# A change to a kernel

A Trainium2 kernel in raw Bass. Each change is traced through the code before it is run; then its result is given, and at the end why.

## The inputs

From the reference program:

~~~python
kernel_name = 'mk_adaln_attn_ffn_d1_seqx_r4_2ea6de'
~~~

The reference program's inputs, by name, type and shape:

~~~text
x: float32 [8, 256, 1024]
itok_B_0_23: int32 [8]
itok_B_3_7: int32 [8]
L0_cond_W: float32 [1024, 1024]
L0_cond_b: float32 [1024]
L0_cond_lora_As: float32 [32, 1024, 16]
L0_cond_lora_Bs: float32 [32, 16, 1024]
L0_attn_w_q: float32 [1024, 1024]
L0_attn_w_k: float32 [1024, 256]
L0_attn_w_v: float32 [1024, 256]
L0_attn_w_o: float32 [1024, 1024]
L0_cond2_weight: float32 [8, 1024, 1024]
L0_ffn_router_w: float32 [4, 1024]
L0_ffn_A: float32 [4, 16, 1024]
L0_ffn_B: float32 [4, 1024, 16]
~~~

## The kernel

This version passes the check below. Parts that the changes do not touch are left out, as marked.

~~~python
from contextlib import ExitStack
import numpy as np
import concourse.bass as bass
from concourse import mybir
P = 128
B, T, D = 8, 256, 1024
KT = D // P
H, G, HD = 32, 8, 32
HG = H // G
NKV = G * HD
NQKV = D + 2 * NKV
R = 16
LORA_SCALE = 2.0
E = 4
ER = E * R
EC = ER + E
FFN_SCALE = 4.0
T2 = 2 * T
PAIRS = B // 2
# ... lines 20 to 25 left out
AX = mybir.AxisListType
BLOCKS = ["k0", "q0", "q1", "q2", "q3", "k1", "q4", "q5", "q6", "q7", "v0", "v1"]
NB = len(BLOCKS)
CHUNKS = 3
CB = NB // CHUNKS
VB = BLOCKS.index("v0")
# ... lines 32 to 36 left out
def f(ap):
    return ap.bitcast(F32)
BASE = 16512
SMALL = BASE
WQ = SMALL + 1024
VW = WQ + VB * 2 * D * 4
E0 = WQ + NB * 2 * D * 4
R0 = E0 + KT * 4 * R * 4
R1 = R0 + 32768
R2 = R1 + 19968
# ... lines 47 to 49 left out
    def at(name, shape, dt, offset):
        return nc.alloc_sbuf_tensor_at(name, shape, dt, offset=offset)
    return at
def fold_stage(nc, sem, at, ctx, wq, v_hi, v_lo, id_sb, idx_sb, ones, W, Wqkv, bias, lora_BT, ident, idx, idx2_sb, idx2,
# ... lines 54 to 66 left out
    psF = ctx.enter_context(nc.psum_tensor("psF", [P, 8, 512], F32))
# ... lines 68 to 282 left out
SEQ_READ = [u for u in SEQ if u[0] != "r"]
NR = len(SEQ_READ)
SEQ_QK = [u for u in SEQ if u[0] in "qk"]
STEPS = 2 * G
N = PAIRS * STEPS
LAST = N - STEPS
# ... lines 289 to 293 left out
        u, _, ks = w.lstrip("+").partition(":")
        first, end = (int(v) for v in ks.split("-")) if ks else (0, KT)
# ... lines 296 to 307 left out
def attend_stage(nc, sem, at, ctx, wq, v_hi, v_lo, id_sb, idx_sb, ones, nmax, nmax_parts, before, ahead, xT, lora_A, b_scratch,
# ... lines 309 to 327 left out
    psP = ctx.enter_context(nc.psum_tensor("psP", [P, 2, 512], F32))
    psS = ctx.enter_context(nc.psum_tensor("psS", [P, 2, 512], F32))
    psT = ctx.enter_context(nc.psum_tensor("psT", [P, 2, 512], F32))
    psO = ctx.enter_context(nc.psum_tensor("psO", [P, 2, T], F32))
    psM = ctx.enter_context(nc.psum_tensor("psM", [P, 512], F32))
    x_landed = [sem(f"x_landed{k}") for k in range(KT)]
    x_hi_done, x_lo_done, x_used = sem("x_hi_done"), sem("x_lo_done"), sem("x_used")
    a_landed, a_hi_done, a_lo_done = sem("a_landed"), sem("a_hi_done"), sem("a_lo_done")
    filled, b_landed = sem("filled"), sem("b_landed")
    proj_done, proj_act, proj_dve = sem("proj_done"), sem("proj_act"), sem("proj_dve")
# ... lines 338 to 349 left out
    st.proj_done, st.proj_act, st.proj_dve, st.s_max = proj_done, proj_act, proj_dve, s_max
    st.exp_done, st.pv_done, st.o_copied, st.o_stored = exp_done, pv_done, o_copied, o_stored
    st.rden_stored, st.x_used = rden_stored, x_used
# ... lines 353 to 368 left out
    def invert(dve, p):
        dve.wait_ge(den_landed, 16 * (p + 1))
        if p:
            dve.wait_ge(rden_stored, 16 * p)
        dve.reciprocal(rden_sb[:], den_sb[:]).then_inc(rden_done, 1)
    def store_rden(sp, p):
        sp.wait_ge(rden_done, p + 1)
        sp.dma_start(pair_rows(rden_scratch, p), rden_sb[:]).then_inc(rden_stored, 16)
    def load_x(sp, p, k):
        if p:
            sp.wait_ge(x_used, KT * (p - 1) + k + 1)
        elif k < KT - 1:
            sp.wait_ge(before.w_used, k + 1)
        else:
            sp.wait_ge(before.tile_done, CHUNKS * KT)
        sp.dma_start(both(x_raw[:, k, 1]), xT[2 * p:2 * p + 2, :, k].rearrange("b p t -> p b t")).then_inc(x_landed[k], 16)
# ... lines 385 to 543 left out
        def step(n):
            p, s = n // STEPS, n % STEPS
            more = n < N and p + 1 < PAIRS
            for unit_ in soon(n, 0):
                if unit_[1][0] == "v" or unit_[1] == "q0":
                    evacuate(*unit_)
            if 1 <= n <= N:
                act.wait_ge(turned, n)
                nc.scalar.activation(nmax_rows[:, (n - 1) % 2], psM[0:16, 0:P], ACT.Copy).then_inc(rows_done, 1)
            if 2 <= n <= N + 1:
                exp(n - 2, 0)
                exp(n - 2, 1)
            if n >= 3:
                copy_o(n - 3)
            for unit_ in soon(n, 0):
                if unit_[1][0] != "v" and unit_[1] != "q0":
                    evacuate(*unit_)
            for unit_ in soon(n, 1):
                evacuate(*unit_)
            if more:
                for k in X_HI.get((s, 0), ()):
                    split_x_hi(act, p + 1, k)
            if 2 <= n <= N + 1:
                exp(n - 2, 2)
                exp(n - 2, 3)
            if more and s == 8:
                split_a_hi(act, p + 1)
            for unit_ in late(n):
                evacuate(*unit_)
            if more:
                for k in X_HI.get((s, 1), ()):
                    split_x_hi(act, p + 1, k)
            ahead.scalar(act, n)
# ... lines 577 to 625 left out
        def step(n):
            p, s = n // STEPS, n % STEPS
            more = n < N and p + 1 < PAIRS
            if n < N:
                maxima(n, 0)
                maxima(n, 1)
            if more:
                for k in X_LO.get((s, 0), ()):
                    split_x_lo(dve, p + 1, k)
            for unit_ in late(n - 1) if n else [(0, "q1")]:
                evacuate(*unit_)
            for unit_ in soon(n, 0):
                if unit_[1] != "q0":
                    evacuate(*unit_)
            ahead.vector(dve, n, 0)
            if n < N:
                maxima(n, 2)
                maxima(n, 3)
                split_maxima(n)
            if p and n < N and s == 6:
                invert(dve, p - 1)
            if more and s == 8:
                split_a_lo(dve, p + 1)
            if more:
                for k in X_LO.get((s, 1), ()):
                    split_x_lo(dve, p + 1, k)
            for unit_ in soon(n, 0):
                if unit_[1] == "q0":
                    evacuate(*unit_)
            for unit_ in soon(n, 1):
                evacuate(*unit_)
            ahead.vector(dve, n, 1)
# ... lines 658 to 662 left out
    def tensor(pe):
# ... lines 664 to 674 left out
        def turn_rows(p):
            free(p, "t")
            pe.wait_ge(proj_dve, read_unit(p, "v3") + 1)
            for t in range(TILES):
                mm = pe.transpose(psP[0:32, bank(p, "t"), t * P:(t + 1) * P],
# ... lines 680 to 685 left out
        def project(p, u, first, end):
# ... lines 687 to 690 left out
            for k in range(first, end):
                for n_, (w, part) in enumerate(((0, 0), (0, 1), (1, 0))):
                    mm = pe.matmul(out, wq[:, i, w, k * P:(k + 1) * P], x[:, k, part],
# ... lines 694 to 700 left out
        def project_v(p, t, first, end):
# ... lines 702 to 709 left out
            for k in range(first, end):
# ... lines 711 to 716 left out
                mm = pe.matmul(out[:, c * V0:c * V0 + NKV], x[:, k, 0, toks], v_lo[:, k], start=False, stop=(k == KT - 1),
# ... lines 718 to 720 left out
        def low_rank_v(p, c):
            free(p, f"r{c}")
            for t in range(2):
                toks = slice(c * T + t * P, c * T + (t + 1) * P)
                mm = pe.matmul(psP[:, bank(p, f"r{c}"), t * NKV:(t + 1) * NKV], u_stack[:, toks],
# ... lines 726 to 740 left out
        def scores(n, i):
            p, g, c, slot = where(n)
            hp, qt = i // 2, i % 2
            if i == 0:
# ... lines 745 to 747 left out
                pe.wait_ge(q_dup[slot], 16 * ((G * p + g) // QS + 1))
# ... lines 749 to 752 left out
            for j in range(2):
                mm = pe.matmul(psS[:, i % 2, j * T:(j + 1) * T], q_stack[0:96, slot, c, 2 * hp + j, qt * P:(qt + 1) * P],
                               k_stack[0:96, c, g], start=True, stop=True)
            mm.then_inc(s_done, 1)
# ... lines 757 to 766 left out
        def outputs(n):
# ... lines 768 to 778 left out
            for h in range(HG):
                mm = pe.matmul(psO[HD * h:HD * h + HD, 1], ones[:], p_sum[:, h * T:(h + 1) * T], start=True, stop=True)
            mm.then_inc(pv_done, 1)
        def turn(n):
# ... lines 783 to 785 left out
            pe.transpose(psM[0:16, 0:P], f(nmax_parts[:, n % 2]), id_sb[:]).then_inc(turned, 1)
        def step(n):
            if n < N:
                scores(n, 0)
                scores(n, 1)
            run_work(n, 0)
            if n >= 3:
                outputs(n - 3)
            if 1 <= n <= N:
                turn(n - 1)
            if 2 <= n <= N + 1:
                scores_t(n - 2, 0)
                scores_t(n - 2, 1)
            if n < N:
                scores(n, 2)
                scores(n, 3)
            run_work(n, 1)
            if 2 <= n <= N + 1:
                scores_t(n - 2, 2)
                scores_t(n - 2, 3)
        for u in ("v0", "v1", "v2", "v3", "t", "k0", "q0", "q1"):
            start_unit(0, u, 0, KT)
        for n in range(N + 3):
            step(n)
    st.ahead_sync, st.ahead_scalar, st.ahead_vector = ahead_sync, ahead_scalar, ahead_vector
    st.sync, st.gpsimd, st.scalar, st.vector, st.tensor = sync, gpsimd, scalar, vector, tensor
    st.load_den, st.invert, st.store_rden = load_den, invert, store_rden
# ... lines 813 to 821 stand in the diff
    ROWS_LOAD = {13: range(4), 16: range(4, 6)}
    WO_LOAD = {1: [0], 2: [1], 3: [2], 4: [3], 5: [4], 6: [5], 7: [6], 8: [7]}
    WO_FREE = ["q1", "q1", "q1", "q2", "q3", "k1", "q4", "q5"]
    WO_SPLIT = {3 + k: k for k in range(KT)}
# ... lines 826 to 850 stand in the diff
    psX = ctx.enter_context(nc.psum_tensor("psX", [P, 2, 512], F32))
# ... lines 852 to 858 stand in the diff
    cond_hi_done, cond_lo_done, cond_used = sem("cond_hi_done"), sem("cond_lo_done"), sem("cond_used")
    ra_hi_done, ra_lo_done = sem("ra_hi_done"), sem("ra_lo_done")
    fb_hi_done, fb_lo_done = sem("fb_hi_done"), sem("fb_lo_done")
    g_copied = sem("g_copied")
    gt_done, gt_copied = sem("gt_done"), sem("gt_copied")
    mid_done = sem("mid_done")
    chain = sem("chain")
    shifted, gate_exp = sem("shifted"), sem("gate_exp")
# ... lines 867 to 889 stand in the diff
            if s == -2:
                sp.wait_ge(before.proj_done, unit(PAIRS - 1, "v3") + 1)
                for i in range(2):
                    sp.wait_ge(before.o_stored[i], 32 * G)
                load_o(sp, 0)
            return
        for k in WO_LOAD.get(s, ()):
# ... lines 897 to 932 stand in the diff
            if KT * n + k >= RAW:
                pool.wait_ge(cond_used, KT * n + k - RAW + 1)
            pool.dma_start(cond_raw[k % RAW][:], cond2[bass.ds(slot, 1), k].rearrange("s p d -> (s p) d")
                           ).then_inc(cond_landed[k % RAW], 16)
# ... lines 937 to 978 stand in the diff
            act.wait_ge(cond_used, r - SPLIT + 1)
        nc.scalar.activation(cond_hi[:, r % SPLIT], cond_raw[r % RAW][:], ACT.Copy).then_inc(cond_hi_done, 1)
    def cond_row_lo(dve, r):
# ... lines 982 to 989 stand in the diff
                pe.wait_ge(ra_lo_done, 1)
                pe.wait_ge(before.s_max, 4 * N)
            else:
                pe.wait_ge(g_copied, n)
        for i, (a, w) in enumerate(((ra_hi, cond_hi[:, r % SPLIT]), (ra_hi, cond_lo[r % RAW]),
                                    (ra_lo, cond_hi[:, r % SPLIT]))):
            for half in range(2):
                mm = pe.matmul(psG[0:EC, half], a[:, k], w[:, half * 512:(half + 1) * 512],
                               start=(k == 0 and i == 0), stop=(k == KT - 1 and i == 2))
        mm.then_inc(cond_used, 1)
    def ahead_scalar(act, n):
        s = n - LAST
        if s in WO_SPLIT:
            k = WO_SPLIT[s]
            act.wait_ge(wo_landed[k], 16)
            nc.scalar.activation(wq[:, k, 0], wo_raw[:, k, 1], ACT.Copy).then_inc(wo_hi_done, 1)
        if s == 2:
            scale_hi(act, 0)
        if s == 13:
            act.wait_ge(const_landed, 16)
            nc.scalar.activation(ra_hi[:], ra_raw[:], ACT.Copy).then_inc(ra_hi_done, 1)
        for r in ROWS_HI.get(s, ()):
            cond_row_hi(act, r)
        if s == 15:
            scale_hi(act, 1)
    def ahead_vector(dve, n, part):
        s = n - LAST
        if part == 1 and s in (1, 2):
            normalise(dve, 0, slice(KT // 2 * (s - 1), KT // 2 * s), s == 2)
        if part == 1 and s in (3, 4):
# ... lines 1020 to 1026 stand in the diff
        if part == 1 and s == 14:
            normalise(dve, 1)
        for r in ROWS_LO.get((s, part), ()):
            cond_row_lo(dve, r)
        if part == 0 and s == 16:
            scale_lo(dve, 1)
    def ahead_gpsimd(pool, n):
        s = n - LAST
        if s in WO_SPLIT:
            k = WO_SPLIT[s]
            pool.wait_ge(wo_hi_done, k + 1)
            pool.tensor_tensor(wq[:, k, 1], wo_raw[:, k, 1], f(wq[:, k, 0]), ALU.subtract).then_inc(wo_lo_done, 1)
        if s == 13:
            pool.wait_ge(before.proj_done, PAIRS * NS)
        if s in ROWS_LOAD:
            load_cond(pool, 0, ROWS_LOAD[s])
# ... lines 1043 to 1251 stand in the diff
    return st
_INS = ["xT", "itok_A", "itok_C", "W", "bias", "lora_A", "lora_BT", "Wqkv", "Wo", "cond2", "RA", "ffn_B", "ident"]
def build(nc, a, outT):
    oT = nc.dram_tensor("o_scratch", (B, P, G, T), F32).ap()
    den_scratch = nc.dram_tensor("den_scratch", (B, HG, G, T), F32).ap()
    rden_scratch = nc.dram_tensor("rden_scratch", (B, HG, G, T), F32).ap()
    b_scratch = nc.dram_tensor("b_scratch", (2, P, NQKV), F32).ap()
    bb_scratch = nc.dram_tensor("bb_scratch", (2, NQKV), F32).ap()
    with ExitStack() as outer:
        def sem(name):
            return outer.enter_context(nc.semaphore(name))
        at = placer(nc)
        wq = at("wq", [P, NB, 2, D], F32R, WQ)
        v_hi, v_lo = at("v_hi", [P, KT, VC], F32R, VW), at("v_lo", [P, KT, NKV], F32R, VW + KT * VC * 4)
        id_sb = at("id_sb", [P, P], F32, SMALL)
        idx_a, idx_c = at("idx_a", [1, B], I32, SMALL + 512), at("idx_c", [1, B], I32, SMALL + 544)
        ones = at("ones", [P, HD], F32, SMALL + 608)
        nmax = at("nmax", [P, 2, HG, 2], F32, SMALL + 736)
        nmax_parts = at("nmax_parts", [P, 2, 2 * HG * 2], F32R, SMALL + 800)
        ahead = Stage()
        with ExitStack() as ctx:
            fold = fold_stage(nc, sem, at, ctx, wq, v_hi, v_lo, id_sb, idx_a, ones, a["W"], a["Wqkv"], a["bias"], a["lora_BT"],
                              a["ident"], a["itok_A"], idx_c, a["itok_C"], b_scratch, bb_scratch)
        with ExitStack() as ctx:
            attend = attend_stage(nc, sem, at, ctx, wq, v_hi, v_lo, id_sb, idx_a, ones, nmax, nmax_parts, fold, ahead, a["xT"],
                                  a["lora_A"], b_scratch, bb_scratch, oT, den_scratch, rden_scratch)
        with ExitStack() as ctx:
            finish = finish_stage(nc, sem, at, ctx, wq, id_sb, idx_c, attend, ahead, a["xT"], oT, rden_scratch, a["Wo"], a["cond2"],
# ... lines 1280 to 1306 left out
def kernel(x, itok_B_0_23, itok_B_3_7, L0_cond_W, L0_cond_b, L0_cond_lora_As, L0_cond_lora_Bs, L0_attn_w_q,
# ... lines 1308 to 1316 left out
        "xT": tiles(np.swapaxes(x, 1, 2)),
# ... lines 1318 to 1336 left out
    outT = nc.dram_tensor("outT", (B, P, KT, T), F32, kind="ExternalOutput").ap()
# ... lines 1338 to 1341 left out
~~~

## The check

Each version is built for the chip and then run in the instruction-level simulator with its race detector on. The run must end, and the outputs must be finite and agree with the reference within bounds. A version can fail by a data race, a semaphore race, a deadlock, NaN or inf, wrong values, a read of memory that it has not written, or a refusal by the build. The simulator fills memory that was never written with NaN and refuses most reads of bytes that still belong to an earlier tile.

## Change 1, to the kernel above

~~~diff
--- before.py
+++ after.py
@@ -813,9 +813,10 @@
     return st
 def finish_stage(nc, sem, at, ctx, wq, id_sb, idx_sb, before, ahead, xT, oT, rden_scratch, Wo, cond2, RA, ffn_B, outT):
     RAW, SPLIT = 4, 2
-    ROWS_AT = [[0], [1], [2], [3], [4], [5], [6, 7], []]
     YT = KT // 2
-    CH = 11
+    ROWS = 2 * KT
+    CH = 6
+    LASTP = PAIRS - 1
     ROWS_HI = {14: [0], 15: [1], 16: [2, 3], 17: [4], 18: [5]}
     ROWS_LO = {(15, 0): [0], (15, 1): [1], (16, 1): [2, 3], (17, 1): [4], (18, 1): [5]}
     ROWS_MULT = {(16, 0): 0, (16, 1): 1, (17, 1): 2, (18, 0): 3, (18, 1): 4}
@@ -826,25 +827,30 @@
     FIRST_TILES = {place: m for m, place in enumerate([(12, 0), (12, 1), (13, 0), (13, 1), (14, 0), (14, 1), (15, 0)])}
     st = Stage()
     wo_raw = at("wo_raw", [P, KT, 2, D], F32, WQ)
-    o_raw = at("o_raw", [P, 2, 2, KT, T], F32, WQ + KT * 2 * D * 4)
+    O_EVEN, O_ODD = WQ + KT * 2 * D * 4, R1 + 18688
+    o_raw = at("o_raw", [P, 2, 2, KT, T], F32, O_EVEN)
+    o_pair = [at(f"o_pair{i}", [P, 2, KT, 2, T], F32, offset) for i, offset in enumerate((O_EVEN, O_ODD))]
+    o_split = [at(f"o_split{i}", [P, 2, KT, 2, T], F32R, offset) for i, offset in enumerate((O_EVEN, O_ODD))]
     ra_raw = at("ra_raw", [P, KT, EC], F32, R0 + 28672)
     ra_hi, ra_lo = at("ra_hi", [P, KT, EC], F32R, E0 + 4096), at("ra_lo", [P, KT, EC], F32R, E0 + 6272)
-    x_sb = at("x_sb", [P, 2, KT, T], F32, R0 + 8192)
-    cond_at = [R1 + 6144, R1 + 10240, R1 + 14336, E0]
+    x_even = at("x_even", [P, YT, 2, 2, T], F32, R0 + 6400)
+    x_odd = [at(f"x_odd{j}", [P, 2, 2, T], F32, offset)
+             for j, offset in enumerate((R0 + 30976, R0 + 35072, R2 + 52736, R2 + 35584))]
+    cond_at = [R1 + 6400, R1 + 10496, R1 + 14592, E0]
     cond_raw = [at(f"cond_raw{i}", [P, D], F32, offset) for i, offset in enumerate(cond_at)]
     cond_lo = [at(f"cond_lo{i}", [P, D], F32R, offset) for i, offset in enumerate(cond_at)]
-    cond_hi = at("cond_hi", [P, SPLIT, D], F32R, R0 + 24576)
-    g_sb = at("g_sb", [EC, D], F32, R2 + 32768)
-    fb_raw = at("fb_raw", [P, D], F32, R2 + 36864)
-    fb_stack = at("fb_stack", [P, D], F32R, R2 + 40960)
-    g_t = at("g_t", [P, KT, EC], F32, R2 + 45056)
-    mid = at("mid", [P, 2, EC], F32, R2 + 47232)
-    shift, gate, losses = (at(name, [P, 2, E], F32, R2 + 51040 + 32 * i) for i, name in enumerate(("shift", "gate", "losses")))
-    top, gsum = (at(name, [P, 2], F32, R2 + 51136 + 32 * i) for i, name in enumerate(("top", "gsum")))
-    wins, chosen = at("wins", [P, 2, E - 1], F32, R2 + 51200), at("chosen", [P, E], F32, R2 + 51232)
-    beats, later = at("beats", [P, 2, E - 1, E], F32, R2 + 51264), at("later", [P, E - 1, E], F32, R2 + 51360)
-    gated = at("gated", [P, 2, P], F32, R2 + 47968)
-    gated_hi, gated_lo = at("gated_hi", [P, T], F32R, R2 + 48992), at("gated_lo", [P, T], F32R, R2 + 50016)
+    cond_hi = at("cond_hi", [P, SPLIT, D], F32R, R0 + 22784)
+    y_sb = [at(f"y_sb{j}", [P, 2, T], F32, offset) for j, offset in enumerate(cond_at)]
+    g_sb = at("g_sb", [EC, D], F32, R2 + 31488)
+    fb_raw = at("fb_raw", [P, D], F32, R2 + 35584)
+    fb_stack = at("fb_stack", [P, D], F32R, R2 + 39680)
+    g_t = [at(f"g_t{c}", [P, KT, EC], F32, R2 + 43776 + 2176 * c) for c in range(2)]
+    gated = [at(f"gated{c}", [P, 2, P], F32, R2 + 43776 + 2176 * c) for c in range(2)]
+    mid = [at(f"mid{c}", [P, 2, EC], F32, R2 + 44800 + 2176 * c) for c in range(2)]
+    gated_hi, gated_lo = at("gated_hi", [P, 2, T], F32R, R2 + 48128), at("gated_lo", [P, 2, T], F32R, R2 + 50176)
+    shift, gate, losses = (at(name, [P, 2, E], F32, R2 + 52224 + 32 * i) for i, name in enumerate(("shift", "gate", "losses")))
+    top, gsum = (at(name, [P, 2], F32, R2 + 52320 + 32 * i) for i, name in enumerate(("top", "gsum")))
+    beats = at("beats", [P, 2, E, E], F32, R2 + 52384)
     psW = ctx.enter_context(nc.psum_tensor("psW", [P, 2, 512], F32))
     psG = ctx.enter_context(nc.psum_tensor("psG", [P, 2, 512], F32))
     psY = ctx.enter_context(nc.psum_tensor("psY", [P, 2, 512], F32))
@@ -852,7 +858,8 @@
     wo_landed = [sem(f"wo_landed{i}") for i in range(KT)]
     wo_hi_done, wo_lo_done = sem("wo_hi_done"), sem("wo_lo_done")
     const_landed, fb_landed = sem("const_landed"), sem("fb_landed")
-    o_landed, x_landed = ([sem(f"{v}_landed_{c}") for c in range(2)] for v in "ox")
+    o_landed = [sem(f"o_landed_{c}") for c in range(2)]
+    x_landed = [sem(f"x2_landed{m}") for m in range(KT)]
     o_normal, o_hi_done, o_lo_done = sem("o_normal"), sem("o_hi_done"), sem("o_lo_done")
     wo_done, x2_done = sem("wo_done"), sem("x2_done")
     cond_landed = [sem(f"cond_landed{i}") for i in range(RAW)]
@@ -867,23 +874,36 @@
     gated_done, gated_turned = sem("gated_done"), sem("gated_turned")
     gated_hi_done, gated_lo_done = sem("gated_hi_done"), sem("gated_lo_done")
     y_done, y_added = sem("y_done"), sem("y_added")
+    z_done, z_copied, z_added = sem("z_done"), sem("z_copied"), sem("z_added")
     stored = sem("stored")
-    def o_part(c, part):
-        return wq[:, VB - 2 * c + part].rearrange("p w (k t) -> p (w k) t", t=T)
-    def o_land(c):
-        return o_raw[:, 1 - c, 1]
-    def rden_land(c):
-        return o_raw[:, 1 - c, 0]
+    def tile(p, m):
+        return KT * (p + 1) + m
+    HALF = tile(LASTP, KT - 1)
+    TILES_OF = [KT * (n + 1) if n < 2 else tile(n // 2 + 1, 0) for n in range(B - 2)] + [HALF + 1, HALF + 2]
+    def two(ap):
+        return ap.rearrange("p c t -> p (c t)")
+    def x_two(p, j):
+        return x_odd[j][:] if p % 2 else x_even[:, j]
+    def x_tile(p, m):
+        return x_two(p, m // 2)[:, m % 2]
+    def o_part(n, part):
+        if n < 2:
+            return wq[:, VB - 2 * n + part].rearrange("p w (k t) -> p (w k) t", t=T)
+        return o_split[n // 2 % 2][:, part, :, n % 2]
+    def o_land(n):
+        return o_raw[:, 1 - n, 1] if n < 2 else o_pair[n // 2 % 2][:, 1, :, n % 2]
+    def rden_land(n):
+        return o_raw[:, 1 - n, 0] if n < 2 else o_pair[n // 2 % 2][:, 0, :, n % 2]
     def load_o(sp, n):
-        if n >= 2:
-            sp.wait_ge(wo_done, KT * (n - 1))
+        if n >= 4:
+            sp.wait_ge(wo_done, tile(n // 2 - 1, 0))
         sp.wait_ge(before.rden_stored, 16 * (n // 2 + 1))
         for h in range(HG):
-            sp.dma_start(rden_land(n % 2)[HD * h:HD * h + HD], rden_scratch[n, h:h + 1].to_broadcast([HD, G, T])
+            sp.dma_start(rden_land(n)[HD * h:HD * h + HD], rden_scratch[n, h:h + 1].to_broadcast([HD, G, T])
                          ).then_inc(o_landed[n % 2], 16)
-        sp.dma_start(o_land(n % 2), oT[n]).then_inc(o_landed[n % 2], 16)
-    def load_x(sp, n):
-        sp.dma_start(x_sb[:, n % 2], xT[n]).then_inc(x_landed[n % 2], 16)
+        sp.dma_start(o_land(n), oT[n]).then_inc(o_landed[n % 2], 16)
+    def load_x(sp, p, m):
+        sp.dma_start(x_tile(p, m), xT[2 * p:2 * p + 2, :, m].rearrange("b p t -> p b t")).then_inc(x_landed[m], 16)
     def ahead_sync(sp, n, part):
         s = n - LAST
         if part == 0:
@@ -897,36 +917,51 @@
             sp.wait_ge(before.proj_done, unit(PAIRS - 1, WO_FREE[k]) + 1)
             sp.dma_start(wo_raw[:, k, 1], Wo[k * P:(k + 1) * P]).then_inc(wo_landed[k], 16)
         if s == 11:
-            sp.wait_ge(before.x_used, KT * (PAIRS - 1) + 4)
-            load_x(sp, 0)
+            sp.wait_ge(before.x_used, KT * (PAIRS - 1) + 6)
+            for m in range(4):
+                load_x(sp, 0, m)
         if s == 12:
             sp.wait_ge(before.proj_done, PAIRS * NS)
             sp.dma_start(ra_raw[:], RA).then_inc(const_landed, 16)
+            for m in range(4, KT):
+                load_x(sp, 0, m)
         if s == 13:
             load_o(sp, 1)
-            load_x(sp, 1)
     def sync(sp):
-        def store(n):
-            for j in range(YT):
-                sp.wait_ge(y_added, YT * n + j + 1)
-                sp.dma_start(outT[n, :, 2 * j:2 * j + 2], x_sb[:, n % 2, 2 * j:2 * j + 2]).then_inc(stored, 16)
+        def store(p):
+            for m in range(KT):
+                sp.wait_ge(y_added, KT * p + m + 1)
+                sp.dma_start(outT[2 * p:2 * p + 2, :, m].rearrange("b p t -> p b t"), x_tile(p, m)).then_inc(stored, 16)
+        def store_two(n, j):
+            sp.dma_start(outT[n, :, 2 * j:2 * j + 2], x_two(LASTP, j)[:, :, n % 2]).then_inc(stored, 16)
         sp.wait_ge(before.pv_done, N)
         sp.wait_ge(before.o_copied, N)
         for half in range(2):
             sp.dma_start(fb_raw[ER * half:ER * (half + 1)], ffn_B).then_inc(fb_landed, 16)
         before.load_den(sp, PAIRS - 1)
-        for n in range(B):
-            if 2 <= n + 1 < B:
-                load_o(sp, n + 1)
-            if n == 0:
-                before.store_rden(sp, PAIRS - 1)
-            if n:
-                store(n - 1)
-                if n + 1 < B:
-                    sp.wait_ge(stored, 16 * YT * n)
-                    load_x(sp, n + 1)
-        store(B - 1)
-        sp.wait_ge(stored, 16 * YT * B)
+        load_o(sp, 2)
+        before.store_rden(sp, PAIRS - 1)
+        load_o(sp, 3)
+        for m in range(KT):
+            if m == 6:
+                sp.wait_ge(fb_lo_done, 1)
+            load_x(sp, 1, m)
+        for p in range(1, PAIRS):
+            if p < LASTP:
+                for n in (2 * p + 2, 2 * p + 3):
+                    load_o(sp, n)
+            store(p - 1)
+            if p < LASTP:
+                sp.wait_ge(stored, 16 * KT * p)
+                for m in range(KT):
+                    load_x(sp, p + 1, m)
+        for n, j in ((B - 2, 0), (B - 2, 1), (B - 2, 2), (B - 1, 0), (B - 2, 3), (B - 1, 1), (B - 1, 2), (B - 1, 3)):
+            if n == B - 2:
+                sp.wait_ge(z_added, j + 1)
+            else:
+                sp.wait_ge(y_added, KT * LASTP + j + 1)
+            store_two(n, j)
+        sp.wait_ge(stored, 16 * (KT * LASTP + 2 * YT))
     def load_cond(pool, n, ks):
         slot = pool.value_load(idx_sb[0:1, n:n + 1], min_val=0, max_val=7)
         for k in ks:
@@ -937,42 +972,58 @@
     def gpsimd(pool):
         for n in range(B):
             load_cond(pool, n, range(6, KT) if n == 0 else range(KT))
+        for j in range(YT):
+            pool.wait_ge(z_copied, j + 1)
+            x = x_two(LASTP, j)[:, :, 0]
+            pool.tensor_tensor(x, x, y_sb[j][:], ALU.add).then_inc(z_added, 1)
     def normalise(dve, n, ks=slice(0, KT), done=True):
-        c = n % 2
-        dve.wait_ge(o_landed[c], 16 * (HG + 1) * (n // 2 + 1))
-        ins = dve.tensor_tensor(o_land(c)[:, ks], o_land(c)[:, ks], rden_land(c)[:, ks], ALU.mult)
+        dve.wait_ge(o_landed[n % 2], 16 * (HG + 1) * (n // 2 + 1))
+        ins = dve.tensor_tensor(o_land(n)[:, ks], o_land(n)[:, ks], rden_land(n)[:, ks], ALU.mult)
         if done:
             ins.then_inc(o_normal, 1)
     def scale_hi(act, n):
         act.wait_ge(o_normal, n + 1)
-        nc.scalar.activation(o_part(n % 2, 0), o_land(n % 2), ACT.Copy).then_inc(o_hi_done, 1)
+        nc.scalar.activation(o_part(n, 0), o_land(n), ACT.Copy).then_inc(o_hi_done, 1)
     def scale_lo(dve, n, ks=slice(0, KT), done=True):
         dve.wait_ge(o_hi_done, n + 1)
-        ins = dve.tensor_tensor(o_part(n % 2, 1)[:, ks], o_land(n % 2)[:, ks], f(o_part(n % 2, 0)[:, ks]), ALU.subtract)
+        ins = dve.tensor_tensor(o_part(n, 1)[:, ks], o_land(n)[:, ks], f(o_part(n, 0)[:, ks]), ALU.subtract)
         if done:
             ins.then_inc(o_lo_done, 1)
-    def residual(dve, n, m):
-        c = n % 2
-        if m == 0:
-            dve.wait_ge(x_landed[c], 16 * (n // 2 + 1))
-        dve.wait_ge(wo_done, KT * n + m + 1)
-        dve.tensor_tensor(x_sb[:, c, m], x_sb[:, c, m], psW[:, m % 2, 0:T], ALU.add).then_inc(x2_done, 1)
-    def w_o_tile(pe, n, m, ks):
-        out = psW[:, m % 2, 0:T]
-        if ks[0] == 0:
-            if n == 0 and m < 2:
-                pe.wait_ge(wo_lo_done, KT)
-                pe.wait_ge(o_lo_done, 1)
-                pe.wait_ge(before.proj_act, PAIRS * NR - 1 + m)
-                pe.wait_ge(before.proj_dve, PAIRS * NR - 1 + m)
-            else:
-                pe.wait_ge(x2_done, KT * n + m - 1)
+    def residual(dve, i):
+        if i < tile(1, 0):
+            p, m = 0, i % KT
+            x, w = x_tile(p, m)[:, i // KT], psW[:, i % 2, 0:T]
+        elif i < HALF:
+            p, m = i // KT - 1, i % KT
+            x, w = two(x_tile(p, m)), psW[:, i % 2]
+        else:
+            p, m = LASTP, KT - 1
+            x, w = x_tile(p, m)[:, i - HALF], psW[:, i % 2, 0:T]
+        if i < KT or tile(1, 0) <= i <= HALF:
+            dve.wait_ge(x_landed[m], 16 * (p + 1))
+        dve.wait_ge(wo_done, i + 1)
+        dve.tensor_tensor(x, x, w, ALU.add).then_inc(x2_done, 1)
+    def w_o_tile(pe, i, m, o, n, ks=range(KT)):
+        out = psW[:, i % 2, 0:n]
+        if ks[0] == 0 and i >= 2:
+            pe.wait_ge(x2_done, i - 1)
         for k in ks:
-            for i, (w, o) in enumerate(((0, 0), (0, 1), (1, 0))):
-                mm = pe.matmul(out, wq[:, k, w, m * P:(m + 1) * P], o_part(n % 2, o)[:, k],
-                               start=(k == 0 and i == 0), stop=(k == KT - 1 and i == 2))
+            for j, (w, part) in enumerate(((0, 0), (0, 1), (1, 0))):
+                mm = pe.matmul(out, wq[:, k, w, m * P:(m + 1) * P], o(part, k),
+                               start=(k == 0 and j == 0), stop=(k == KT - 1 and j == 2))
         if ks[-1] == KT - 1:
             mm.then_inc(wo_done, 1)
+    def one_tile(pe, n, m, ks=range(KT)):
+        if n == 0 and m < 2:
+            pe.wait_ge(wo_lo_done, KT)
+            pe.wait_ge(o_lo_done, 1)
+            pe.wait_ge(before.proj_act, PAIRS * NR - 1 + m)
+            pe.wait_ge(before.proj_dve, PAIRS * NR - 1 + m)
+        w_o_tile(pe, KT * n + m, m, lambda part, k: o_part(n, part)[:, k], T, ks)
+    def pair_tile(pe, p, m, ks=range(KT)):
+        w_o_tile(pe, tile(p, m), m, lambda part, k: two(o_split[p % 2][:, part, k]), T2, ks)
+    def half_tile(pe, c):
+        w_o_tile(pe, HALF + c, KT - 1, lambda part, k: o_split[LASTP % 2][:, part, k, c], T)
     def cond_row_hi(act, r):
         act.wait_ge(cond_landed[r % RAW], 16 * (r // RAW + 1))
         if r >= SPLIT:
@@ -982,8 +1033,8 @@
         dve.wait_ge(cond_hi_done, r + 1)
         dve.tensor_tensor(cond_lo[r % RAW][:], cond_raw[r % RAW][:], f(cond_hi[:, r % SPLIT]),
                           ALU.subtract).then_inc(cond_lo_done, 1)
-    def cond_row(pe, n, k):
-        r = KT * n + k
+    def cond_row(pe, r):
+        n, k = r // KT, r % KT
         pe.wait_ge(cond_lo_done, r + 1)
         if k == 0:
             if n == 0:
@@ -1020,7 +1071,7 @@
             scale_lo(dve, 0, slice(KT // 2 * (s - 3), KT // 2 * (s - 2)), s == 4)
         m = FIRST_TILES.get((s, 0) if part else (s - 1, 1))
         if m is not None:
-            residual(dve, 0, m)
+            residual(dve, m)
         if part == 1 and s == 13:
             dve.wait_ge(ra_hi_done, 1)
             dve.tensor_tensor(ra_lo[:], ra_raw[:], f(ra_hi[:]), ALU.subtract).then_inc(ra_lo_done, 1)
@@ -1043,209 +1094,306 @@
     def ahead_tensor(pe, n, part):
         m = FIRST_TILES.get((n - LAST, part))
         if m is not None:
-            w_o_tile(pe, 0, m, range(KT))
-        k = ROWS_MULT.get((n - LAST, part))
-        if k is not None:
-            cond_row(pe, 0, k)
+            one_tile(pe, 0, m)
+        r = ROWS_MULT.get((n - LAST, part))
+        if r is not None:
+            cond_row(pe, r)
+    def turned_at(n):
+        return psY if n % 2 else psX
     def scalar(act):
-        def cond_row(r):
-            cond_row_hi(act, r)
         def gates(n):
-            act.wait_ge(shifted, n)
+            act.wait_ge(shifted, n + 1)
             nc.scalar.activation(gate[:], shift[:], ACT.Exp).then_inc(gate_exp, 1)
         def gated_part(n):
-            act.wait_ge(gated_turned, n)
-            nc.scalar.activation(gated_hi[:], psX[:, 1, 0:T], ACT.Copy, scale=FFN_SCALE).then_inc(gated_hi_done, 1)
-        def batch(n):
-            if n:
-                gates(n)
-                cond_row(KT * n + 2)
-                cond_row(KT * n + 3)
-                gated_part(n)
-            for k in (4, 5, 6, 7) if n else (6, 7):
-                cond_row(KT * n + k)
-            if n and n + 1 < B:
-                scale_hi(act, n + 1)
-            if n == 0:
-                act.wait_ge(fb_landed, 32)
-                nc.scalar.activation(fb_stack[:], fb_raw[:], ACT.Copy).then_inc(fb_hi_done, 1)
+            act.wait_ge(gated_turned, n + 1)
+            nc.scalar.activation(gated_hi[:, n % 2], psX[:, n % 2, 0:T], ACT.Copy, scale=FFN_SCALE).then_inc(gated_hi_done, 1)
+        def copy_g(n):
             act.wait_ge(cond_used, KT * (n + 1))
             nc.scalar.activation(g_sb[:], psG[0:EC].rearrange("p a b -> p (a b)"), ACT.Copy).then_inc(g_copied, 1)
-            if n + 1 < B:
-                cond_row(KT * (n + 1))
-                cond_row(KT * (n + 1) + 1)
+        def turn_copies(n):
+            for half in range(2):
+                act.wait_ge(gt_done, 2 * n + half + 1)
+                nc.scalar.activation(g_t[n % 2][:, 4 * half:4 * half + 4],
+                                     turned_at(n)[:, half, 0:4 * EC].rearrange("p (k e) -> p k e", k=4),
+                                     ACT.Copy).then_inc(gt_copied, 1)
+        def first():
+            cond_row_hi(act, 6)
+            cond_row_hi(act, 7)
+            act.wait_ge(fb_landed, 32)
+            nc.scalar.activation(fb_stack[:], fb_raw[:], ACT.Copy).then_inc(fb_hi_done, 1)
+            copy_g(0)
+            cond_row_hi(act, KT)
+            cond_row_hi(act, KT + 1)
+            turn_copies(0)
+        def second():
+            gates(0)
+            for m in range(KT):
+                if m < 6:
+                    cond_row_hi(act, KT + m + 2)
+                if m == 3:
+                    scale_hi(act, 2)
+                if m == 5:
+                    scale_hi(act, 3)
+            copy_g(1)
+            for r in range(2):
+                cond_row_hi(act, ROWS + r)
+            turn_copies(1)
+            gates(1)
+        def pair(p):
+            a, b = 2 * p, 2 * p + 1
+            for m in range(KT - 1):
+                if m < 2:
+                    gated_part(a - 2 + m)
+                if m == 3:
+                    copy_g(a)
+                for r in range(2 * m + 2, 2 * m + 4):
+                    cond_row_hi(act, ROWS * p + r)
+                if m == 3:
+                    turn_copies(a)
+                if p < LASTP and m in (2, 4):
+                    scale_hi(act, a + 2 if m == 2 else b + 2)
+            copy_g(b)
+            if p < LASTP:
+                for r in range(2):
+                    cond_row_hi(act, ROWS * (p + 1) + r)
+                turn_copies(b)
+                gates(a)
+                gates(b)
+        def copy_y(j):
+            act.wait_ge(z_done, j + 1)
+            nc.scalar.activation(y_sb[j][:], z_bank(j).rearrange("p (m t) -> p m t", m=2), ACT.Copy).then_inc(z_copied, 1)
         act.wait_ge(before.pv_done, N)
         act.wait_ge(before.o_copied, N)
-        for n in range(B):
-            batch(n)
-        gates(B)
-        gated_part(B)
+        first()
+        second()
+        for p in range(1, PAIRS):
+            pair(p)
+        gates(B - 2)
+        turn_copies(B - 1)
+        gated_part(B - 2)
+        gates(B - 1)
+        copy_y(0)
+        copy_y(1)
+        gated_part(B - 1)
+        copy_y(2)
+        copy_y(3)
+    def z_bank(j):
+        return psY[:, j] if j < 2 else psW[:, j - 2]
+    def last_bank(j):
+        return psG[:, j] if j < 2 else psY[:, j - 2]
     def vector(dve):
-        def cond_row(r):
-            cond_row_lo(dve, r)
         def gates(n):
             done = [0]
+            middle = psX[:, n % 2, 0:2 * EC].rearrange("p (t e) -> p t e", t=2)
+            logit = mid[n % 2][:, :, ER:EC]
             def step(ins):
                 done[0] += 1
                 ins.then_inc(chain, 1)
-                dve.wait_ge(chain, CH * (n - 1) + done[0] + 1)
-            def wide(ap):
-                return ap.unsqueeze(2).to_broadcast([P, 2, E])
-            dve.wait_ge(mid_done, n)
-            step(dve.tensor_copy(mid[:], psX[:, 0, 0:2 * EC].rearrange("p (t e) -> p t e", t=2)))
-            logit = mid[:, :, ER:EC]
-            step(dve.tensor_reduce(top[:], logit, AX.X, ALU.max))
-            dve.tensor_tensor(shift[:], logit, wide(top[:]), ALU.subtract).then_inc(shifted, 1)
-            for i in range(E - 1):
-                ins = dve.tensor_tensor(beats[:, :, i], logit[:, :, i:i + 1].to_broadcast([P, 2, E]), logit, ALU.is_ge)
+                dve.wait_ge(chain, CH * n + done[0] + 1)
+            dve.wait_ge(mid_done, n + 1)
+            dve.tensor_reduce(top[:], middle[:, :, ER:EC], AX.X, ALU.max)
+            step(dve.tensor_copy(mid[n % 2][:], middle))
+            dve.tensor_tensor(shift[:], logit, top[:].unsqueeze(2).to_broadcast([P, 2, E]), ALU.subtract).then_inc(shifted, 1)
+            for i in range(E):
+                if i:
+                    ins = dve.tensor_tensor(beats[:, :, i, 0:i], logit[:, :, 0:i], logit[:, :, i:i + 1].to_broadcast([P, 2, i]),
+                                            ALU.is_lt)
+                if i < E - 1:
+                    ins = dve.tensor_tensor(beats[:, :, i, i + 1:E], logit[:, :, i:i + 1].to_broadcast([P, 2, E - 1 - i]),
+                                            logit[:, :, i + 1:E], ALU.is_ge)
             step(ins)
-            step(dve.tensor_tensor(beats[:], beats[:], later[:].unsqueeze(1).to_broadcast([P, 2, E - 1, E]), ALU.mult))
-            dve.tensor_reduce(wins[:], beats[:], AX.X, ALU.add)
             step(dve.tensor_reduce(losses[:], beats[:].rearrange("p t i j -> p t j i"), AX.X, ALU.add))
-            step(dve.tensor_tensor(losses[:, :, 0:E - 1], losses[:, :, 0:E - 1], wins[:], ALU.subtract))
-            step(dve.tensor_tensor(losses[:], losses[:], chosen[:].unsqueeze(1).to_broadcast([P, 2, E]), ALU.is_lt))
-            dve.wait_ge(gate_exp, n)
-            step(dve.tensor_tensor(gate[:], gate[:], losses[:], ALU.mult))
+            dve.wait_ge(gate_exp, n + 1)
+            step(dve.scalar_tensor_tensor(gate[:], losses[:], 1.5, gate[:], ALU.is_lt, ALU.mult))
             step(dve.tensor_reduce(gsum[:], gate[:], AX.X, ALU.add))
             step(dve.reciprocal(gsum[:], gsum[:]))
-            step(dve.tensor_tensor(gate[:], gate[:], wide(gsum[:]), ALU.mult))
+            assert done[0] == CH
             for t in range(2):
                 for copy in range(2):
-                    ins = dve.tensor_tensor(gated[:, t, copy * ER:(copy + 1) * ER].rearrange("p (e r) -> p e r", e=E),
-                                            mid[:, t, 0:ER].rearrange("p (e r) -> p e r", e=E),
-                                            gate[:, t].unsqueeze(2).to_broadcast([P, E, R]), ALU.mult)
-            assert done[0] == CH
+                    ins = dve.scalar_tensor_tensor(gated[n % 2][:, t, copy * ER:(copy + 1) * ER].rearrange("p (e r) -> p e r", e=E),
+                                                   mid[n % 2][:, t, 0:ER].rearrange("p (e r) -> p e r", e=E), gsum[:, t:t + 1],
+                                                   gate[:, t].unsqueeze(2).to_broadcast([P, E, R]), ALU.mult, ALU.mult)
             ins.then_inc(gated_done, 1)
         def gated_part(n):
-            dve.wait_ge(gated_hi_done, n)
-            dve.scalar_tensor_tensor(gated_lo[:], psX[:, 1, 0:T], FFN_SCALE, f(gated_hi[:]),
+            dve.wait_ge(gated_hi_done, n + 1)
+            dve.scalar_tensor_tensor(gated_lo[:, n % 2], psX[:, n % 2, 0:T], FFN_SCALE, f(gated_hi[:, n % 2]),
                                      ALU.mult, ALU.subtract).then_inc(gated_lo_done, 1)
-        def turn_copies(n):
-            for half in range(2):
-                dve.wait_ge(gt_done, 2 * n + half + 1)
-                dve.tensor_copy(g_t[:, 4 * half:4 * half + 4],
-                                psX[:, half, 0:4 * EC].rearrange("p (k e) -> p k e", k=4)).then_inc(gt_copied, 1)
-        def add_y(n, j):
-            c = (n - 1) % 2
-            dve.wait_ge(y_done, YT * (n - 1) + j + 1)
-            dve.tensor_tensor(x_sb[:, c, 2 * j:2 * j + 2], x_sb[:, c, 2 * j:2 * j + 2],
-                              psY[:, j % 2].rearrange("p (m t) -> p m t", m=2), ALU.add).then_inc(y_added, 1)
-        def batch(n):
-            if n:
-                gates(n)
+        def add_y(p, m):
+            dve.wait_ge(y_done, KT * p + m + 1)
+            x = two(x_tile(p, m))
+            dve.tensor_tensor(x, x, psY[:, m % 2], ALU.add).then_inc(y_added, 1)
+        def add_last(j):
+            dve.wait_ge(y_done, KT * LASTP + j + 1)
+            x = x_two(LASTP, j)[:, :, 1]
+            dve.tensor_tensor(x, x, last_bank(j).rearrange("p (m t) -> p m t", m=2), ALU.add).then_inc(y_added, 1)
+        def first():
+            cond_row_lo(dve, 6)
+            dve.memset(beats[:], 0.0).then_inc(chain, 1)
+            cond_row_lo(dve, 7)
+            residual(dve, KT - 1)
+            before.invert(dve, PAIRS - 1)
+            dve.wait_ge(fb_hi_done, 1)
+            dve.tensor_tensor(fb_stack[ER:P], fb_raw[ER:P], f(fb_stack[ER:P]), ALU.subtract).then_inc(fb_lo_done, 1)
+            cond_row_lo(dve, KT)
+            cond_row_lo(dve, KT + 1)
+        def second():
+            residual(dve, KT)
+            gates(0)
             for m in range(KT):
-                if m == 7 and n:
-                    turn_copies(n)
-                if n:
-                    residual(dve, n, m)
-                if m < 6 and (n or m >= 4):
-                    cond_row(KT * n + m + 2)
-                if m == 5 and n == 0:
-                    residual(dve, 0, KT - 1)
-                if m == 7 and n == 0:
-                    turn_copies(n)
-                if n == 0:
-                    if m == 1:
-                        for e in range(E):
-                            ins = dve.memset(chosen[:, e:e + 1], e - 1.5)
-                        for i in range(E - 1):
-                            dve.memset(later[:, i, 0:i + 1], 0.0)
-                            ins = dve.memset(later[:, i, i + 1:E], 1.0)
-                        ins.then_inc(chain, 1)
-                else:
-                    if m == 1:
-                        gated_part(n)
-                    if m in (2, 3):
-                        add_y(n, 2 * (m - 2))
-                        add_y(n, 2 * (m - 2) + 1)
-                if m == 3 and n and n + 1 < B:
-                    normalise(dve, n + 1)
-                if m == 6 and n and n + 1 < B:
-                    scale_lo(dve, n + 1)
-                if m == 6 and n == 0:
-                    before.invert(dve, PAIRS - 1)
-                if m == 6 and n == 0:
-                    dve.wait_ge(fb_hi_done, 1)
-                    dve.tensor_tensor(fb_stack[ER:P], fb_raw[ER:P], f(fb_stack[ER:P]),
-                                      ALU.subtract).then_inc(fb_lo_done, 1)
-            if n + 1 < B:
-                cond_row(KT * (n + 1))
-                cond_row(KT * (n + 1) + 1)
-        for n in range(B):
-            batch(n)
-        gates(B)
-        gated_part(B)
+                if m:
+                    residual(dve, KT + m)
+                if m < 6:
+                    cond_row_lo(dve, KT + m + 2)
+                if m in (2, 3):
+                    normalise(dve, m)
+                if m in (5, 6):
+                    scale_lo(dve, m - 3)
+            for r in range(2):
+                cond_row_lo(dve, ROWS + r)
+            gates(1)
+        def pair(p):
+            a, b = 2 * p, 2 * p + 1
+            for m in range(KT - 1):
+                residual(dve, tile(p, m))
+                if m < 2:
+                    gated_part(a - 2 + m)
+                for r in range(2 * m + 2, 2 * m + 4):
+                    cond_row_lo(dve, ROWS * p + r)
+                if 2 <= m < 6:
+                    add_y(p - 1, 2 * m - 4)
+                    add_y(p - 1, 2 * m - 3)
+                if p < LASTP and m in (1, 2):
+                    normalise(dve, a + m + 1)
+                if p < LASTP and m in (5, 6):
+                    scale_lo(dve, a + m - 3)
+            residual(dve, tile(p, KT - 1))
+            if p < LASTP:
+                for r in range(2):
+                    cond_row_lo(dve, ROWS * (p + 1) + r)
+                gates(a)
+                gates(b)
+        first()
+        second()
+        for p in range(1, PAIRS):
+            pair(p)
+        gates(B - 2)
+        residual(dve, HALF + 1)
+        gated_part(B - 2)
+        gates(B - 1)
+        gated_part(B - 1)
         for j in range(YT):
-            add_y(B, j)
+            add_last(j)
     def tensor(pe):
         def turn_g(n):
             if n == 0:
                 pe.wait_ge(before.o_copied, N)
+            elif n % 2 and n > 1:
+                pe.wait_ge(y_added, KT * (n // 2))
             pe.wait_ge(g_copied, n + 1)
             for half in range(2):
                 for k in range(4):
                     kk = 4 * half + k
-                    mm = pe.transpose(psX[:, half, k * EC:(k + 1) * EC], g_sb[:, kk * P:(kk + 1) * P],
+                    mm = pe.transpose(turned_at(n)[:, half, k * EC:(k + 1) * EC], g_sb[:, kk * P:(kk + 1) * P],
                                       id_sb[0:EC, 0:EC])
                 mm.then_inc(gt_done, 1)
-        def middle(n):
+        def middle(n, ts=range(2)):
+            c = n % 2
             pe.wait_ge(gt_copied, 2 * n + 2)
-            for t in range(2):
+            for t in ts:
                 for k in range(KT):
                     if t == 0 and k == KT - 1:
-                        pe.wait_ge(x2_done, KT * (n + 1))
-                    mm = pe.matmul(psX[:, 0, t * EC:(t + 1) * EC], x_sb[:, n % 2, k, t * P:(t + 1) * P], g_t[:, k],
+                        pe.wait_ge(x2_done, TILES_OF[n])
+                    mm = pe.matmul(psX[:, c, t * EC:(t + 1) * EC], x_tile(n // 2, k)[:, c, t * P:(t + 1) * P], g_t[c][:, k],
                                    start=(k == 0), stop=(k == KT - 1))
-            mm.then_inc(mid_done, 1)
+            if ts[-1] == 1:
+                mm.then_inc(mid_done, 1)
         def turn_gated(n):
-            pe.wait_ge(gated_done, n)
+            pe.wait_ge(gated_done, n + 1)
             for t in range(2):
-                mm = pe.transpose(psX[:, 1, t * P:(t + 1) * P], gated[:, t], id_sb[:])
+                mm = pe.transpose(psX[:, n % 2, t * P:(t + 1) * P], gated[n % 2][:, t], id_sb[:])
             mm.then_inc(gated_turned, 1)
-        def y_tile(n, j):
+        def y_tile(p, m):
+            if m == 0:
+                pe.wait_ge(gated_lo_done, 2 * p + 2)
+                if p == 0:
+                    pe.wait_ge(fb_lo_done, 1)
+            if KT * p + m >= 2:
+                pe.wait_ge(y_added, KT * p + m - 1)
+            for i, g in enumerate((gated_hi, gated_lo)):
+                mm = pe.matmul(psY[:, m % 2], fb_stack[:, m * P:(m + 1) * P], two(g[:]), start=(i == 0), stop=(i == 1))
+            mm.then_inc(y_done, 1)
+        def y_two(n, j, out, done):
             if j == 0:
-                pe.wait_ge(gated_lo_done, n)
-                if n == 1:
-                    pe.wait_ge(fb_lo_done, 1)
-            if j >= 2 or n > 1:
-                pe.wait_ge(y_added, YT * (n - 1) + j - 1)
+                pe.wait_ge(gated_lo_done, n + 1)
             for m in (2 * j, 2 * j + 1):
                 for i, g in enumerate((gated_hi, gated_lo)):
-                    mm = pe.matmul(psY[:, j % 2, (m % 2) * T:(m % 2 + 1) * T], fb_stack[:, m * P:(m + 1) * P], g[:],
+                    mm = pe.matmul(out[:, m % 2 * T:(m % 2 + 1) * T], fb_stack[:, m * P:(m + 1) * P], g[:, n % 2],
                                    start=(i == 0), stop=(i == 1))
-            mm.then_inc(y_done, 1)
+            mm.then_inc(done, 1)
         def first():
-            cond_row(pe, 0, 5)
-            w_o_tile(pe, 0, KT - 1, range(KT))
-            cond_row(pe, 0, 6)
-            cond_row(pe, 0, 7)
+            cond_row(pe, 5)
+            one_tile(pe, 0, KT - 1)
+            cond_row(pe, 6)
+            cond_row(pe, 7)
             pe.wait_ge(o_lo_done, 2)
-            w_o_tile(pe, 1, 0, range(KT))
+            one_tile(pe, 1, 0)
             turn_g(0)
             middle(0)
-        def batch(n):
-            pe.wait_ge(o_lo_done, n + 1)
-            for m in range(KT):
-                if m == 7:
-                    w_o_tile(pe, n, m, range(4))
-                    turn_g(n)
-                    w_o_tile(pe, n, m, range(4, KT))
-                elif n > 1 or m:
-                    w_o_tile(pe, n, m, range(KT))
-                for k in ROWS_AT[m]:
-                    cond_row(pe, n, k)
-                if m == 1:
-                    turn_gated(n)
-                if m in (2, 3):
-                    y_tile(n, 2 * (m - 2))
-                    y_tile(n, 2 * (m - 2) + 1)
-            middle(n)
+        def second():
+            cond_row(pe, KT)
+            for m in range(1, KT - 1):
+                one_tile(pe, 1, m)
+                cond_row(pe, KT + m)
+            cond_row(pe, KT + 7)
+            one_tile(pe, 1, KT - 1, range(4))
+            turn_g(1)
+            one_tile(pe, 1, KT - 1, range(4, KT))
+            middle(1)
+        def pair(p):
+            a, b = 2 * p, 2 * p + 1
+            pe.wait_ge(o_lo_done, b + 1)
+            for m in range(KT - 1):
+                if m == 4:
+                    pair_tile(pe, p, m, range(4))
+                    turn_g(a)
+                    pair_tile(pe, p, m, range(4, KT))
+                else:
+                    pair_tile(pe, p, m)
+                cond_row(pe, ROWS * p + 2 * m)
+                cond_row(pe, ROWS * p + 2 * m + 1)
+                if m < 2:
+                    turn_gated(a - 2 + m)
+                elif m < 6:
+                    y_tile(p - 1, 2 * m - 4)
+                    y_tile(p - 1, 2 * m - 3)
+            if p < LASTP:
+                pair_tile(pe, p, KT - 1, range(4))
+                cond_row(pe, ROWS * p + 14)
+                cond_row(pe, ROWS * p + 15)
+                pair_tile(pe, p, KT - 1, range(4, KT))
+                turn_g(b)
+                middle(a)
+                middle(b)
         first()
-        for n in range(1, B):
-            batch(n)
-        turn_gated(B)
+        second()
+        for p in range(1, PAIRS):
+            pair(p)
+        half_tile(pe, 0)
+        cond_row(pe, ROWS * LASTP + 14)
+        cond_row(pe, ROWS * LASTP + 15)
+        middle(B - 2)
+        half_tile(pe, 1)
+        turn_g(B - 1)
+        middle(B - 1, range(1))
+        turn_gated(B - 2)
+        middle(B - 1, range(1, 2))
         for j in range(YT):
-            y_tile(B, j)
+            y_two(B - 2, j, z_bank(j), z_done)
+        turn_gated(B - 1)
+        for j in range(YT):
+            if j >= 2:
+                pe.wait_ge(z_copied, j - 1)
+            y_two(B - 1, j, last_bank(j), y_done)
     ahead.sync, ahead.gpsimd, ahead.scalar, ahead.vector = ahead_sync, ahead_gpsimd, ahead_scalar, ahead_vector
     ahead.tensor = ahead_tensor
     st.sync, st.gpsimd, st.scalar, st.vector, st.tensor = sync, gpsimd, scalar, vector, tensor
~~~

### Trace

1. Hunks in order.
 - Constants: `CH = 6`, `ROWS = 16`, `LASTP = 3`.
 - Buffers: batches become pairs. New are `o_pair`/`o_split` at `O_EVEN`/`O_ODD`, `x_even`/`x_odd`, `y_sb` over `cond_at`, two copies each of `g_t`/`gated`/`mid`, and `beats` [P,2,4,4].
 - Semaphores: `x_landed` becomes one per tile m; `z_done`, `z_copied`, `z_added` are new.
 - Loads and stores: `load_o`, `load_x(p, m)` and `sync` are rewritten.
 - Pool adds y for batch 6.
 - `residual`, `w_o_tile` and `cond_row` use flat indices.
 - Scalar, vector and tensor programs are rewritten; turn copies move from vector to scalar; `turned_at` picks psY or psX.

2. Layout. WQ=17536, E0=115840, R0=117888, R1=150656, R2=170624. `x_even` is R0+6400..22784, `cond_hi` ..30976, `x_odd[0]` ..35072, `x_odd[1]` ..39168, which is R1+6400. The three cond slots run R1+6400..18688, `o_pair[1]` R1+18688..R2+31488, `g_sb` ..35584, `fb_raw` ..39680, `fb_stack` ..43776, the `g_t` pair ..48128, `gated_hi` and `gated_lo` ..52224, `beats` ends at 52512, `x_odd[2]` is 52736..56832. The top is 227456, under 229376. Where `den_sb`, `rden_sb` and the attend buffers in R1/R2 lie is left out, so their overlap with `O_ODD` cannot be settled.

3. `ra_raw` R0+28672..30848 overlaps `cond_hi` slot 1 (R0+26880..30976). Can scalar write row 1 at s=15 before vector reads `ra_raw` at s=13? Scalar's step 15 does `act.wait_ge(turned, n)`, which follows the maxima of step 14, after the s=13 subtract. Closed. `x_odd[3]` lies on `fb_raw`; `if m == 6: sp.wait_ge(fb_lo_done, 1)` covers both readers.

4. Aliased `g_t[c]`, `gated[c]`, `mid[c]`. `gates(n)` writes after `mid_done`, so middle(n) has finished with `g_t[c]`. Turn copies of n+2 wait `gt_done`, issued on the tensor engine after `turn_gated(n)`. For n=7, `turn_gated(5)` has run in pair(3). Matmuls complete in program order by the Trainium skill's TensorE page. Closed.

5. The chain: one memset increment, then steps copy, beats, losses, masked gate, sum, reciprocal: six, matching `CH`. gates(0) first waits 2, last 7; gates(1) first waits 8. The ranking counts i<j as `is_ge` and i>j as strict; the diagonal is zero from the memset. `losses < 1.5` keeps two experts. Values hold.

6. PSUM. psX serves `turn_g` for even n in both banks. In pair(1) the m=2 `y_tile(0, 0)` waits `gated_lo_done` 2 before `turn_g(2)` at m=4, so both gated reads are over. psY for odd n: `pe.wait_ge(y_added, KT * (n // 2))` gives 8 for n=3. At the end z uses psY 0,1 and psW 0,1: `middle(7)` waits `gt_copied` 16 and `x2_done` 41, so both are drained. The last y uses psG after `g_copied` 8 (waited in `turn_g(7)`), then psY after `z_copied` 1 and 2. Closed.

7. Tile counts. HALF=39, bank 1; index 40, bank 0. `half_tile(pe, 1)` waits `x2_done` 39, so index 38 in bank 0 is read. `TILES_OF` is 8,16,24,24,32,32,40,41, matching the residual order.

8. Deadlock at the tail. Tensor `middle(7)` needs scalar `turn_copies(7)`, which sits after `gates(6)` on scalar; that needs `shifted` 7 from vector, which needs `mid_done` 7 from `middle(6)`, issued earlier. It also needs residual 40, which is after gates(6) on vector. No cycle.

9. `o_landed[0]` is shared by loads 0, 2, 4, 6. Can load 4 start before normalise(2) has met 160? Load 4 waits `wo_done` 16; tile 15 waits `x2_done` 14, and residual 13 follows normalise(2) and (3). Closed. Load 6 waits `wo_done` 24, hence residual 21, after normalise(4) and (5).

10. `x_landed[m]` asked the same question. In `sync`, p=1: `store(p - 1)`, then `sp.wait_ge(stored, 16 * KT * p)` =128, then `load_x(sp, p + 1, m)` for all m. Stored 128 needs `y_added` 8, the last from `add_y(0, 7)`. In vector pair(1), m=5 runs residual 21 (tile 5), then `add_y(p - 1, 2 * m - 4)` and the next: 6 and 7. Residuals 22 and 23, which do `dve.wait_ge(x_landed[m], 16 * (p + 1))` =32 for m=6 and 7, come afterwards.

11. So at the moment `load_x(2, 6)` is issued, `x_landed[6]` has been observed only to 16 (pair 0). `load_x(1, 6)` brings it to 32 and `load_x(2, 6)` to 48, and no wait orders the first landing before the second issue. The wait for 32 can be met by increments of the later load, or a mix. For m=0..5 the wait of 32 has passed on vector before `y_added` 8, so those six close.

12. Does another path close m=6? `load_o` 4 and 5 wait `wo_done` 16, earlier still. `middle(2)` needs `x2_done` 24, after both. Sync itself never waits on `x_landed`. Both loads go to different bytes (`x_odd[3]`, `x_even`), so only the wait is at stake. The Trainium skill's DMA page says completion is not FIFO per issuing engine and that two DMAs in flight on one semaphore can satisfy the earlier one's wait early. It also says semaphore writes land after an SDMA engine's earlier writes, which with k=16 on the stores would protect the chip in practice; that is no semaphore wait, and a detector working from waits need not count it.

13. The case recurs at p=2: `load_x(3, 6)` waits stored 256, from `add_y(1, 7)` in pair(2) at m=5, while residual 30 waits `x_landed[6]` at 48 later. The printed passing code instead waits for consumption before reloading a semaphore, as in `sp.wait_ge(x_used, KT * (p - 1) + k + 1)`.

14. Pool's `z_added`: it reads `y_sb[j]` after `z_copied`, in SBUF only; scalar writes `y_sb` after `z_done`, after the last cond row. `store_two` waits `z_added` or `y_added`. Closed.

15. Weighing: layout, PSUM, chain and tail close on printed lines apart from the unseen den buffers. The one printed ordering gap is `x_landed[6]` and `x_landed[7]`, reused for the next pair's load before the previous wait is known to have passed. The forecast is a semaphore race on those waits, with the doubt that the detector may credit queue order.

Verdict before the run: it fails with a semaphore race (chance of passing: 33 in 100).

### Result

The version failed with a data race.

~~~text
RaceCondition: Single-core race (core 0)
READ(x_even_98) without proper synchronization with prior op WRITE(x_even_98) which is DVE instruction #795, but this READ is only synchronized with DVE instructions through #793.
Prior Instruction I-5259 : DVE TensorTensor wait:S[wo_done]>=15 out=[dt.float32@x_even_98_set+3328:[[4096, 128], [1, 256]]] in=[dt.float32@x_even_98_set+3328:[[4096, 128], [1, 256]], dt.float32@psW_set:[[1024, 128], [1, 256]]] op=AluOpType.add  update:S[x2_done]++1
Current Instruction I-11214 :  PE Matmult out=[dt.float32@psX_set+512:[[1024, 128], [1, 68]]] in=[dt.float32@g_t1_120_set+408:[[544, 128], [1, 68]], dt.float32@x_even_98_set+3328:[[4096, 128], [1, 128]]] start_tensor_calc=False stop_tensor_calc=False tile_size=(128, 128) tile_position=(0, 0) 
~~~

## Trying a fix

PE reads `x_even` at element 3328, which is 3*1024 + 256: tile 6, batch 1. DVE #795, waiting `wo_done` 15, is residual 14. The read is `middle(1)`, t=0, k=6. Tile 15 waited only `x2_done` 14, and row 15's low part is issued before residual 14. The old vector `turn_copies` followed residual m=6, so `gt_copied` covered it; the change moved these copies to scalar. A repair must give k=6 its own count, `TILES_OF[n] - 1`. A wait inside `middle` serves every batch and leaves the copies on scalar. The same slip, an ordering borrowed from work that precedes the last residuals, stands in `sync`: `stored` does not cover the `x_landed[6]` and `x_landed[7]` waits (trace steps 10 to 13), so those reloads wait for their residuals.

~~~diff
--- before.py
+++ after.py
@@ -955,4 +955,6 @@
                 sp.wait_ge(stored, 16 * KT * p)
                 for m in range(KT):
+                    if m >= 6:
+                        sp.wait_ge(x2_done, tile(p, m) + 1)
                     load_x(sp, p + 1, m)
         for n, j in ((B - 2, 0), (B - 2, 1), (B - 2, 2), (B - 1, 0), (B - 2, 3), (B - 1, 1), (B - 1, 2), (B - 1, 3)):
@@ -1302,6 +1304,6 @@
             for t in ts:
                 for k in range(KT):
-                    if t == 0 and k == KT - 1:
-                        pe.wait_ge(x2_done, TILES_OF[n])
+                    if t == 0 and k >= KT - 2:
+                        pe.wait_ge(x2_done, TILES_OF[n] - KT + 1 + k)
                     mm = pe.matmul(psX[:, c, t * EC:(t + 1) * EC], x_tile(n // 2, k)[:, c, t * P:(t + 1) * P], g_t[c][:, k],
                                    start=(k == 0), stop=(k == KT - 1))
~~~

For n=1 the waits become 15 before k=6 and 16 before k=7, so both residuals are ordered before their reads. The reloads wait 23 and 24, then 31 and 32; those residuals need only tiles and loads issued earlier, so no cycle arises. No bytes move and no increments are added. The remaining doubt is a hidden fault, chiefly overlaps of `O_ODD` or `x_odd` with attend buffers whose lines are left out. Chance of passing: 84 in 100.

The patched version passed the check.

The run confirms that the x2 ordering fault is gone; the patched version was not run on a chip. The `middle` hunk cures it. "A repair must give k=6 its own count" is too strong: one wait for `TILES_OF[n]` before k=6 would also order both reads, though it would hold k=6 for the residual of tile 7 as well. The `sync` hunk, which no run tested alone, adds more order than needed: the reloads of `x_landed[6]` and `x_landed[7]` can no longer be issued before the residuals of the pair before. "`stored` does not cover" is false: by their shapes all 16 engines carry these loads and the later stores, so each `stored` increment follows the load's.

## Why change 1 failed

A PE read of DVE output needs a wait that covers that instruction. The rule comes from the message and the code; the Trainium skill's architecture page says that engines synchronise only through semaphores. Before the change `gt_copied`, incremented on vector, supplied that order without naming tile 6. Afterwards a chip could read x before the residual is added, depending on timing (not run).

The trace in hindsight. Step 7 stopped short: "`TILES_OF` is 8,16,24,24,32,32,40,41, matching the residual order." That is true of the totals, but the step did not check that the wait comes before every read it protects. Step 1 noted that turn copies move to scalar, but step 4 examined only the aliasing of `g_t`, `gated` and `mid` and never asked what `gt_copied` had covered. Step 15 was therefore false in calling `x_landed[6]` and `x_landed[7]` "The one printed ordering gap".

Listing vector's order in `second()`, row 15, `scale_lo(dve, 2)`, residual 14, would have shown the gap. In `pair`, rows 14 and 15 follow tile 6's residual, so their `cond_lo_done` covers it.

Steps 10 to 13 suspected the reload. Step 11's "no wait orders the first landing before the second issue" and "The wait for 32 can be met by increments of the later load, or a mix" are both false, and so is step 13's "The case recurs at p=2". The eight stores come after `load_x(1, 6)` on the same queue, `stored` 128 is a real wait, and the skill's strongly ordered increments, with k=16 from these 128-partition shapes, put the load's increments first. For a `wait_ge`, an increment ordered after those that the wait counted is safe, even if the wait has not yet passed.

To carry over. When a copy or other increment moves to another engine, list what its semaphore implied through the old engine's program order, and check every read after that wait, including those just before a later explicit wait.
